# A change to a kernel

A Trainium2 kernel in raw Bass. Each change is traced through the code before it is run; then its result is given, and at the end why.

## The inputs

From the reference program:

~~~python
kernel_name = 'mk_vit_tower_d2_tok_img1024_r4_7f2948'
~~~

The reference program's inputs, by name, type and shape:

~~~text
x: float32 [8, 3, 256, 256]
L0_tok_scharr: float32 [2, 1, 3, 3]
L0_attn_w_qkv: float32 [256, 768]
L0_attn_b_qkv: float32 [768]
L0_attn_w_proj: float32 [256, 256]
L0_attn_b_proj: float32 [256]
L0_ffn_weight: float32 [256, 256]
L1_attn_W_qkv: float32 [768, 256]
L1_attn_b_qkv: float32 [768]
L1_attn_W_proj: float32 [256, 256]
L1_attn_b_proj: float32 [256]
L1_attn_proj_mat: float32 [64, 16]
L1_ffn_clip_x: float32 [1]
L1_ffn_clip_down: float32 [1]
L1_ffn_w_gate: float32 [704, 256]
L1_ffn_w_up: float32 [704, 256]
L1_ffn_w_down: float32 [256, 704]
~~~

## The kernel

This version passes the check below. Parts that the changes do not touch are left out, as marked.

~~~python
from contextlib import ExitStack
import concourse.bass as bass
from concourse import mybir
F32 = mybir.dt.float32
BF16 = mybir.dt.bfloat16
ALU = mybir.AluOpType
ACT = mybir.ActivationFunctionType
AX = mybir.AxisListType
RMAX = bass.bass_isa.ReduceOp.max
RADD = bass.bass_isa.ReduceOp.add
P = 128
IMG, CH, S, D = 8, 3, 256, 256
T = S // P
KC = D // P
NH, HD = 16, 16
NF = 64
VW = 32
SLOTS = NH * VW // P
HID = 704
MC = (HID + P - 1) // P
HLAST = HID - (MC - 1) * P
PARTS = 3
PRODUCTS = 6
STACK = PRODUCTS * HD
AUG = STACK + PARTS
GROUPS = 8
CT = 4
CHUNKS = IMG * T // CT
CTOK = CT * P
GRAY = (0.2989, 0.587, 0.114)
# ... lines 31 to 37 stand in the diff
         "proj0": 0, "turn1": 0, "ternary": 0, "turn2": 1, "q1": 0, "k1": 1, "v1": 0,
         "max1": 0, "kv": 1, "kv_turned": 1, "heads1": 1, "proj1": 1}
def later(b):
    return not (isinstance(b, int) and b == 0)
# ... lines 42 to 50 left out
def first(b):
    return isinstance(b, int) and b == 0
class Buffer:
    def __init__(self, tensor):
        self.tensor, self.note = tensor, None
    def fill(self, pe, i, reader, per, count, lag):
# ... lines 57 to 65 left out
def build(nc, x, scharr, w0, b0, wp0, bp0, wt, w1, b1, wp1, bp1, pm, clip_x, clip_d, wg, wu, wd, out):
    with ExitStack() as ctx:
        def sb(name, shape, dt=F32):
            return ctx.enter_context(nc.sbuf_tensor(name, shape, dt))
# ... lines 70 to 76 left out
        wT = [sb(f"ffn_wt{i}", [P, KC, MC * P], BF16) for i in range(2)]
        wdT = sb("ffn_wdt", [P, MC, D], BF16)
        scale = [sb(f"ffn_scale{i}", [P, MC]) for i in range(2)]
# ... lines 80 to 82 left out
        per_image_layers(nc, x, scharr, w0, b0, wp0, bp0, wt, w1, b1, wp1, bp1, pm, clip_x, clip_d, wg, wu, wd,
                         hall, xall, ident, identb, ones, small, stat, wT, wdT, scale, dcols, sig, xmaxs)
        gated_feed_forward(nc, hall, xall, ident, identb, small, stat, wT, wdT, scale, dcols, sig, xmaxs, out)
def per_image_layers(nc, x, scharr, w0, b0, wp0, bp0, wt, w1, b1, wp1, bp1, pm, clip_x, clip_d, wg, wu, wd,
                     hall, xall, ident, identb, ones, small, stat, wT, wdT, scale, dcols, sig, xmaxs):
    with ExitStack() as ctx:
        def sb(name, shape, dt=F32):
            return ctx.enter_context(nc.sbuf_tensor(name, shape, dt))
        def psum(name, shape, dt=F32):
            return ctx.enter_context(nc.psum_tensor(name, shape, dt))
        def sem(name):
# ... lines 94 to 102 stand in the diff
        bqk = [sb(f"bqk{i}", [P, 4]) for i in range(2)]
        bv = [sb(f"bv{i}", [P, D]) for i in range(2)]
        bproj = [sb(f"bproj{i}", [P, D]) for i in range(2)]
        pms = sb("pms", [AUG, NF], BF16)
        pmf = sb("pmf", [HD, NF])
        pmp = sb("pmp", [HD, PARTS, NF], BF16)
# ... lines 109 to 117 stand in the diff
        mv = [sb(f"mv{i}", [P, T, 2]) for i in range(4)]
        vare = [sb(f"vare{i}", [P, T]) for i in range(4)]
# ... lines 120 to 122 left out
        xt = sb("xt", [P, KC, S])
        qkf = [sb(f"qkf{i}", [P, 4, S]) for i in range(2)]
        parts = [sb(f"parts{i}", [P, PARTS, 4, S], BF16) for i in range(2)]
        qs = [sb(f"qs{i}", [AUG, NH, S], BF16) for i in range(2)]
        ks = [sb(f"ks{i}", [AUG, NH, S], BF16) for i in range(2)]
# ... lines 128 to 132 left out
        mt = [sb(f"mt{i}", [PARTS * NH, S], BF16) for i in range(2)]
        pt = sb("pt", [P, 4, 2, T, S])
        kp = sb("kp", [P, T, NH * NF])
        qp = sb("qp", [P, NH // 2, S])
        kvt = sb("kvt", [P, D])
        kvd = sb("kvd", [P, NH // 2, 2, VW])
        outt = sb("outt", [P, SLOTS * S])
# ... lines 140 to 143 left out
        at = sb("at", [P, KC, S])
# ... lines 145 to 147 left out
        wn = [ptf[:, i * MC * D:(i + 1) * MC * D].rearrange("p (m d) -> p m d", d=D) for i in range(2)]
        wdn = kpf[:, 0:KC * HID].rearrange("p (c n) -> p c n", c=KC)
        wq = [qpb[:, i * MC * D:(i + 1) * MC * D].rearrange("p (m d) -> p m d", d=D) for i in range(2)]
        wdq = outt[:].bitcast(BF16)[:, 0:KC * HID].rearrange("p (c n) -> p c n", c=KC)
        diag = kpf[:, KC * HID:KC * HID + KC * P].rearrange("p (c n) -> p c n", c=KC)
        winv = sb("ffn_winv", [P, 2 * MC + KC])
        dscale = sb("ffn_dscale", [P, KC])
        clip = sb("ffn_clip", [P, 2])
        w_rows = [P] * (MC - 1) + [HLAST]
# ... lines 157 to 164 left out
        def place(name):
            return places[PLACE[name]]
        max_ps = [(heads_out[:, 0, :] if PLACE[n] == 4 else place(n)).bitcast(BF16) for n in ("max0", "max1")]
        taps_in = sem("taps_in")
# ... lines 169 to 176 stand in the diff
        ones_rows = sem("ones_rows")
        bias_scaled = sem("bias_scaled")
# ... lines 179 to 183 left out
        w8_in = sems("w8_in", 3)
# ... lines 185 to 191 left out
        clip_set = sem("clip_set")
        xmax_done = sem("xmax_done")
# ... lines 194 to 200 stand in the diff
        stats = sems("stats", 4)
        aggr = sems("aggr", 4)
# ... lines 203 to 240 left out
        kvt_done = sem("kvt_done")
        kv_ps = sem("kv_ps")
# ... lines 243 to 250 stand in the diff
                sp.dma_start(dst, src).then_inc(s, 16)
            def load_column(dst, src, s):
                sp.dma_start(dst, src, allow_slow_non_contiguous=True).then_inc(s, 16)
            def load_x(b):
# ... lines 255 to 265 stand in the diff
            def stack_part(b, L, pi):
                if pi == 0:
                    sp.wait_ge(high[L], b + 1)
                else:
                    sp.wait_ge(rest[L], b * 3 + (1 + pi))
                for row in ROWS_OF_PART[pi]:
                    stack(L, 0, row, pi)
                for row in ROWS_OF_PART[pi] if L == 1 else KEY_ROWS_OF_PART[pi]:
                    stack(L, 1, row, pi)
            def send_max(b, L):
                sp.wait_ge(mt_done[L], b + 1)
                sp.dma_start(qs[L][STACK:AUG], mt[L][:]).then_inc(mrow_in[L], 16)
            def load_qkv(i, w, bq):
                load(wqkv[i][:], w.rearrange("(c p) n -> p c n", p=P), qkv_in[i])
                load_column(bqk[i][:], bq[0:2 * D].rearrange("(c p) -> p c", p=P), qkv_in[i])
                load(bv[i][:], bq[2 * D:3 * D].rearrange("(a n) -> a n", a=1).to_broadcast([P, D]), qkv_in[i])
            def load_square(i, wp, bp):
# ... lines 283 to 299 stand in the diff
                load(stat[:, 1:2], clip_d.rearrange("(a n) -> a n", a=1).to_broadcast([P, 1]), misc_in)
                load_square(0, wp0, bp0)
                load_qkv(1, w1, b1)
                load_square(1, wp1, bp1)
            def stack_projection():
                sp.wait_ge(pm_split, 5)
                for r, pi in enumerate((0, 0, 0, 1, 1, 2)):
                    load(pms[r:STACK:PRODUCTS], pmp[:, pi, :], pms_in)
            def step(i):
                here = present(i)
                if here[1]:
                    send_max(i + 1, 0)
                if here[0]:
# ... lines 313 to 342 stand in the diff
                               (kvd[:], 0.0), (va[0][:, :, :, HD + 1:VW], 0.0), (va[1][:, :, :, HD + 1:VW], 0.0),
                               (va[0][:, :, :, HD:HD + 1], 1.0), (va[1][:, :, :, HD:HD + 1], 1.0),
                               (mpart[0][:], 0.0), (mpart[1][:], 0.0)):
                g.memset(dst, value).then_inc(consts, 1)
            pool.wait_ge(consts, N_CONST - 2)
            g.affine_select(out=ident[:], in_=ident[:], compare_op=ALU.not_equal, fill=1.0, base=0,
                            pattern=[[-1, P]], channel_multiplier=1).then_inc(consts, 1)
            pool.wait_ge(consts, N_CONST - 1)
            g.tensor_copy(identb[:], ident[:]).then_inc(consts, 1)
            pool.wait_ge(consts, N_CONST)
# ... lines 353 to 356 left out
            def rstd_of(b, k):
                pool.wait_ge(aggr[k], b * 2 + 2)
                g.tensor_tensor(vare[k][:], mv[k][:, :, 1], small[:, 0:2], ALU.add).then_inc(rstd_done[k], 1)
                pool.wait_ge(rstd_done[k], b * 2 + 1)
                g.tensor_tensor(rstd[k][:], vare[k][:], small[:, 2:4], ALU.pow).then_inc(rstd_done[k], 1)
            def add_bias(b, L, tokens_done):
                pool.wait_ge(tokens_done, b + 1)
                if first(b):
                    pool.wait_ge(square_in[L], N_SQUARE[L])
                if later(b):
                    pool.wait_ge(h_add[L], b)
                g.tensor_tensor(hb[L][:], h[2 * L][:], bproj[L][:].unsqueeze(1).to_broadcast([P, T, D]),
                                ALU.add).then_inc(hb_done[L], 1)
# ... lines 370 to 372 left out
            def step(i):
                here = present(i)
                if here[0]:
                    add_bias(i, 0, h0_done)
# ... lines 377 to 385 left out
                if here[1]:
                    if first(i + 1):
                        ternary_mean()
            run_steps(nc.gpsimd, step, 2, 1)
        @block.vector
# ... lines 391 to 412 stand in the diff
                    v.memset(wT[k][:, :, HID:MC * P], 0.0).then_inc(w8_rows, 1)
                v.memset(wdT[HLAST:P, MC - 1, :], 0.0).then_inc(w8_rows, 1)
            def round_weights(k):
                w, q = ((wn[0], wq[0]), (wn[1], wq[1]), (wdn, wdq))[k]
                sc = (scale[0][:], scale[1][:], dscale[:])[k]
                n = KC if k == 2 else MC
                iv = winv[:, k * MC:k * MC + n]
                dve.wait_ge(w8_in[k], 16 if k == 2 else 32)
                if k == 0:
                    dve.wait_ge(w8_rows, 5)
                v.tensor_reduce(sc, w, AX.X, ALU.max, apply_absolute_value=True).then_inc(w8_scaled[k], 1)
                dve.wait_ge(w8_scaled[k], 1)
                v.tensor_scalar(sc, sc, 1.0 / QMAX, None, ALU.mult).then_inc(w8_scaled[k], 1)
                dve.wait_ge(w8_scaled[k], 2)
                v.reciprocal(iv, sc).then_inc(w8_scaled[k], 1)
                dve.wait_ge(w8_scaled[k], 3)
                for m in range(n):
                    v.tensor_scalar(w[:, m, :], w[:, m, :], iv[:, m:m + 1], ROUND, ALU.mult,
                                    ALU.add).then_inc(w8_scaled[k], 1)
                dve.wait_ge(w8_scaled[k], 3 + n)
                v.tensor_scalar(q, w, ROUND, None, ALU.subtract).then_inc(w8_round[k], 1)
                if k == 2:
                    for c in range(KC):
                        v.tensor_scalar(diag[:, c, :], ident[:], dscale[:, c:c + 1], None,
# ... lines 437 to 443 stand in the diff
                dve.wait_ge(gray_done, b * 2 + 1)
                v.scalar_tensor_tensor(gpad[:, :, 1:D + 1], xin[:, 4:6, :], GRAY[2], gray_r[:], ALU.mult,
                                       ALU.add).then_inc(gray_done, 1)
            def tokens(b):
                if first(b):
                    dve.wait_ge(consts, N_CONST)
                dve.wait_ge(edge_abs, b + 1)
                if later(b):
                    dve.wait_ge(hb_done[0], b)
                v.tensor_tensor(h[0][:], edge[:, 0], edge[:, 1], ALU.add).then_inc(h0_done, 1)
            def tokens_of(b, k, t):
                return h[k][:, t, :] if k < 3 else hall[:, b, t * D:(t + 1) * D]
            def norm_stats(b, k):
                src_done = (h0_done, h_add[0], h2_done, h_add[1])[k]
# ... lines 458 to 466 left out
            def norm_apply(b, k):
                dve.wait_ge(rstd_done[k], b * 2 + 2)
                for t in range(T):
                    dst = xn[k][:, t, :] if k < 3 else xall[:, b, t * D:(t + 1) * D]
                    v.tensor_scalar(dst, tokens_of(b, k, t), mv[k][:, t, 0:1], rstd[k][:, t:t + 1], ALU.subtract,
                                    ALU.mult).then_inc(ln_done[k], 1)
# ... lines 473 to 477 left out
            def values(b, L):
                if first(b):
                    dve.wait_ge(qkv_in[L], N_QKV)
# ... lines 481 to 483 left out
                v.tensor_tensor(va[L][:, :, :, 0:HD], src, bias, ALU.add).then_inc(v_done[L], 1)
# ... lines 485 to 515 left out
            def key_max(b, t):
# ... lines 517 to 519 left out
                v.tensor_tensor(kp[:, t, :].rearrange("p (n f) -> p n f", f=NF), feats[t],
                                negk[:, t, :].unsqueeze(2).to_broadcast([P, NH, NF]),
                                ALU.add).then_inc(ksub, 1)
            def key_values(b):
                dve.wait_ge(kv_ps, b + 1)
                src = place("kv_turned")[:, 0:D].rearrange("p (q e) -> p q e", e=VW)
                for a in range(2):
                    rows = slice(NF * a, NF * a + NF)
                    v.tensor_copy(kvd[rows, :, a, :], src[rows]).then_inc(kv_done, 1)
            def normalise(b, L):
# ... lines 530 to 532 left out
                else:
                    v.tensor_scalar(den[:], o_view[:, :, :, HD], DEN_EPS, None, ALU.add).then_inc(den_done, 1)
# ... lines 535 to 537 left out
                v.tensor_tensor(ao[:].rearrange("p t (n e) -> p t n e", e=HD), o_view[:, :, :, 0:HD],
                                rec[L][:].unsqueeze(3).to_broadcast([P, T, NH, HD]),
                                ALU.mult).then_inc(norm_done[L], 1)
            def residual(b, L):
# ... lines 542 to 544 left out
                v.tensor_tensor(dst, place(f"proj{L}").rearrange("p (t d) -> p t d", t=T), hb[L][:], ALU.add).then_inc(h_add[L], 1)
            def ternary_residual(b):
# ... lines 547 to 549 left out
                v.tensor_tensor(h[2][:], place("ternary").rearrange("p (t d) -> p t d", t=T), h[1][:], ALU.add).then_inc(h2_done, 1)
            def scale_key_bias():
                dve.wait_ge(qkv_in[0], N_QKV)
                v.tensor_scalar(bqk[0][:, 2:4], bqk[0][:, 2:4], 0.25, None, ALU.mult).then_inc(bias_scaled, 1)
            def weights():
                dve.wait_ge(clip_exp, 1)
                v.tensor_scalar(clip[:], clip[:], 1.0, None, ALU.add).then_inc(clip_set, 1)
# ... lines 557 to 559 left out
                dve.wait_ge(misc_in, N_MISC)
                v.tensor_scalar(pmf[:], pmf[:], 0.5, None, ALU.mult).then_inc(n, 1)
# ... lines 562 to 569 left out
                dve.wait_ge(square_in[0], N_SQUARE[0])
# ... lines 571 to 574 left out
                v.tensor_scalar(stat[:, 6:7], stat[:, 5:6], 1.0 / (D * D), TERN_EPS, ALU.mult, ALU.max).then_inc(n, 1)
# ... lines 576 to 578 left out
                v.tensor_scalar(wtern[:], wtern[:], stat[:, 7:8], ROUND, ALU.mult, ALU.add).then_inc(n, 1)
# ... lines 580 to 582 left out
                v.tensor_scalar(wtern[:], wtern[:], -1.0, stat[:, 6:7], ALU.max, ALU.mult).then_inc(n, 1)
            def step(i):
# ... lines 585 to 616 left out
                    normalise(i - 2, 1)
                if here[-1]:
                    split_high(i - 1, 1)
# ... lines 620 to 626 stand in the diff
                if here[-2]:
                    residual(i - 2, 1)
# ... lines 629 to 631 left out
                if here[2]:
                    gray(i + 2)
# ... lines 634 to 642 stand in the diff
                    query_max(i - 1, 1)
                    split_max(i - 1, 1)
                if here[0]:
                    normalise(i, 0)
                if here[1]:
                    split_high(i + 1, 0)
# ... lines 649 to 654 stand in the diff
        def _(act):
            a = nc.scalar
            def gray_red(b):
                act.wait_ge(x_in, b * 16 + 16)
                if later(b):
                    act.wait_ge(gray_done, b * 2)
                a.activation(gray_r[:], xin[:, 0:2, :], ACT.Copy, scale=GRAY[0]).then_inc(gray_red_done, 1)
            def edge_maps(b):
# ... lines 663 to 670 stand in the diff
                act.wait_ge(xt_ps[k], b + 1)
                a.activation(xt[:].rearrange("p c s -> p (c s)"), place(f"turn{k}"),
                             ACT.Copy).then_inc(xt_done[k], 1)
            def biased(b, L, qk):
                if first(b) and qk == 0:
                    act.wait_ge(qkv_in[L], N_QKV)
# ... lines 677 to 679 left out
                for c in range(KC):
                    j = 2 * qk + c
                    a.activation(qkf[L][:, j, :], place(f"{'qk'[qk]}{L}")[:, c * S:(c + 1) * S], ACT.Identity,
                                 bias=bqk[L][:, j:j + 1],
                                 scale=0.25 if qk == 1 and L == 0 else 1.0).then_inc(qk_f32[L], 1)
# ... lines 685 to 687 left out
            def max_rows(b, L):
                act.wait_ge(mt_ps[L], b + 1)
                a.activation(mt[L][:], max_ps[L][0:PARTS * NH, 0:S], ACT.Copy).then_inc(mt_done[L], 1)
# ... lines 691 to 705 left out
            def key_values(b):
                act.wait_ge(kvt_ps, b + 1)
                a.activation(kvt[:], place("kv")[:, 0:D], ACT.Copy).then_inc(kvt_done, 1)
            def heads_to_sbuf(b, L):
# ... lines 710 to 718 stand in the diff
                act.wait_ge(w8_ps, 3)
                a.activation(wdT[:, 0:4, :].rearrange("p m d -> p (m d)"), heads_b[:, 0, :],
                             ACT.Copy).then_inc(w8_done, 1)
                a.activation(wdT[:, 4, :], heads_b[:, 1, 0:D], ACT.Copy).then_inc(w8_done, 1)
                a.activation(wdT[0:HLAST, 5, :], heads_b[0:HLAST, 1, D:2 * D], ACT.Copy).then_inc(w8_done, 1)
                act.wait_ge(w8_ps, 4)
                a.activation(dcols[:], bank[0][:, 0:D], ACT.Copy).then_inc(w8_done, 1)
            def heads_turned(b, L):
                act.wait_ge(at_ps[L], b + 1)
                a.activation(at[:].rearrange("p c s -> p (c s)"), place(f"heads{L}"), ACT.Copy).then_inc(at_done[L], 1)
            def step(i):
# ... lines 730 to 740 left out
                if here[-1]:
                    heads_to_sbuf(i - 1, 0)
                if here[0]:
# ... lines 744 to 750 stand in the diff
                    key_exp(i - 2, 0)
                    max_rows(i - 2, 1)
# ... lines 753 to 758 stand in the diff
                    key_values(i - 2)
                    query_exp(i - 2, 0)
# ... lines 761 to 776 left out
        def _(pe):
            mm = nc.tensor.matmul
# ... lines 779 to 782 left out
            def fill(name, i, reader, per, count, lag):
                return buffers[PLACE[name]].fill(pe, i, reader, per, count, lag)
            def turn(src, dst):
                for c in range(KC):
                    for t in range(T):
                        last = tr(dst[:, c * S + t * P:c * S + (t + 1) * P], src[:, t, c * P:(c + 1) * P], ident[:])
                return last
            def conv(i, k, o):
# ... lines 791 to 805 stand in the diff
                dst = fill(f"turn{site}", i, xt_done[site], 1, 1, -k)
                if first(i + k) and site == 0:
                    pe.wait_ge(consts, N_CONST)
                pe.wait_ge(ln_done[site], (i + k) * 2 + 2)
                turn(xn[site], dst).then_inc(xt_ps[site], 1)
            def queries_keys(i, k, L, qk):
                dst = fill(f"{'qk'[qk]}{L}", i, qk_f32[L], 4, 2 * qk + 2, -k)
                if qk == 0:
                    if first(i + k):
                        pe.wait_ge(qkv_in[L], N_QKV)
                    pe.wait_ge(xt_done[2 * L], i + k + 1)
                for c in range(KC):
                    for kc in range(KC):
                        col = (2 * qk + c) * P
                        last = mm(dst[:, c * S:(c + 1) * S], wqkv[L][:, kc, col:col + P], xt[:, kc, :],
                                  start=(kc == 0), stop=(kc == KC - 1))
                last.then_inc(qkv_ps[L], 1)
            def square(dst, lhs, w):
                for t in range(T):
                    for kc in range(KC):
                        last = mm(dst[:, t * D:(t + 1) * D], lhs[:, kc, t * P:(t + 1) * P], w[:, kc, :],
                                  start=(kc == 0), stop=(kc == KC - 1))
                return last
            def value_product(i, k, L):
                dst = fill(f"v{L}", i, v_done[L], 1, 1, -k)
                square(dst, xt, wqkv[L][:, :, 2 * D:3 * D]).then_inc(qkv_ps[L], 1)
            def turn_max(i, k, L):
                b = i + k
                fill(f"max{L}", i, mt_done[L], 1, 1, -k)
                pe.wait_ge(msplit[L], b * 4 + 4)
                for t in range(T):
                    last = tr(max_ps[L][:, t * P:(t + 1) * P],
                              mpart[L][:, t, :, :].rearrange("p a n -> p (a n)"), identb[:])
                last.then_inc(mt_ps[L], 1)
            def row_scores(i, k, groups):
                b = i + k
                if groups[0] == 0:
                    pe.wait_ge(stack_in[0], b * N_STACK + N_STACK)
                for g in groups:
                    t = g // 4
                    dst = scores[g % 2].fill(pe, i, smax[0], GROUPS, g + 1, -k)
                    for j in range(4):
                        n = 4 * (g % 4) + j
                        last = mm(dst[:, j // 2, (j % 2) * S:(j % 2 + 1) * S], qs[0][0:STACK, n, t * P:(t + 1) * P],
                                  ks[0][0:STACK, n, :], start=True, stop=True)
                    last.then_inc(s_ps, 1)
            def attend(i, k, r):
# ... lines 853 to 857 left out
                for kt in range(T):
                    for j in range(4):
                        g = 2 * r + j // 2
                        last = mm(o_slots[VW * j:VW * (j + 1), r, :], va[0][:, kt, 4 * r + j, :],
                                  pt[:, g % 4, j % 2, kt, :], start=(kt == 0), stop=(kt == T - 1))
                last.then_inc(pv_done, 1)
            def column_scores(i, k, groups):
# ... lines 865 to 869 left out
                for g in groups:
                    dst = scores[g % 2].fill(pe, i, exp_done, GROUPS, g + 1, -k)
                    for j in range(2):
                        n = 2 * g + j
                        for kt in range(T):
                            last = mm(dst[:, j, kt * S:(kt + 1) * S], ks[0][0:AUG, n, kt * P:(kt + 1) * P],
                                      qs[0][0:AUG, n, :], start=True, stop=True)
                    last.then_inc(st_ps, 1)
            def turn_heads(i, k, L):
                heads.fill(pe, i, norm_done[L], 1, 1, -k)
                pe.wait_ge(outt_done[L], i + k + 1)
                for t in range(T):
                    for q in range(SLOTS):
                        last = tr(heads_out[:, t, q * P:(q + 1) * P], outt[:, q * S + t * P:q * S + (t + 1) * P],
                                  ident[:])
                last.then_inc(outb_ps[L], 1)
            def features(i, k, qk, t):
                b = i + k
                if qk == 0 and t == 0:
                    pe.wait_ge(stack_in[1], b * N_STACK + N_STACK)
                    if first(b):
                        pe.wait_ge(pms_in, N_PMS)
                src, reader = ((qs[1], smax[1]), (ks[1], ksub))[qk]
                dst = scores[t].fill(pe, i, reader, 2, t + 1, -k)
                for n in range(NH):
                    last = mm(dst[:, n // 8, (n % 8) * NF:(n % 8 + 1) * NF], src[0:STACK, n, t * P:(t + 1) * P],
                              pms[0:STACK, :], start=True, stop=True)
                last.then_inc(f_ps, 1)
            def query_features(i, k, g):
# ... lines 899 to 902 left out
                for q in range(4):
                    for j in range(2):
                        last = mm(dst[NF * j:NF * j + NF, q // 2, (q % 2) * S:(q % 2 + 1) * S], pms[:, :],
                                  qs[1][:, 2 * (4 * g + q) + j, :], start=True, stop=True)
                last.then_inc(qf_ps, 1)
            def key_values(i, k):
# ... lines 909 to 912 left out
                for half in range(2):
                    for a in range(2):
                        col = P * half + NF * a
                        for t in range(T):
                            for j in range(4):
                                n = 2 * (4 * half + j) + a
                                last = mm(dst[VW * j:VW * (j + 1), col:col + NF], va[1][:, t, n, :],
                                          kp[:, t, n * NF:(n + 1) * NF], start=(t == 0), stop=(t == T - 1))
                last.then_inc(kvt_ps, 1)
            def turn_key_values(i, k):
                dst = fill("kv_turned", i, kv_done, 2, 2, -k)
                pe.wait_ge(kvt_done, i + k + 1)
                for half in range(2):
                    last = tr(dst[:, P * half:P * (half + 1)], kvt[:, P * half:P * (half + 1)], ident[:])
                last.then_inc(kv_ps, 1)
            def linear_heads(i, k):
# ... lines 929 to 932 left out
                for p in range(NH // 2):
                    rows = slice(2 * VW * (p % 2), 2 * VW * (p % 2 + 1))
                    last = mm(o_slots[rows, p // 2, :], kvd[:, p].rearrange("k a e -> k (a e)"), qp[:, p, :],
                              start=True, stop=True)
                last.then_inc(o1_ps, 1)
# ... lines 938 to 941 left out
            def project(i, k, L):
# ... lines 943 to 945 left out
                if isinstance(b, int) and b == 0:
                    pe.wait_ge(square_in[L], N_SQUARE[L])
# ... lines 948 to 955 left out
            def turn_weights(i):
                for k in range(2):
                    scores[k].fill(pe, i, w8_done, 0, k + 1, 0)
                    pe.wait_ge(w8_round[k], 1)
                    for kc in range(KC):
                        for m, n in enumerate(w_rows):
                            last = tr(score_b[k][:, kc, m * P:m * P + n], wq[k][0:n, m, kc * P:(kc + 1) * P],
                                      identb[0:n, 0:n])
                    last.then_inc(w8_ps, 1)
                heads.fill(pe, i, w8_done, 0, 5, 0)
                pe.wait_ge(w8_round[2], 1)
                for m, n in enumerate(w_rows):
                    for kc in range(KC):
                        col = (m % 4) * D + kc * P
                        last = tr(heads_b[0:n, m // 4, col:col + P], wdq[:, kc, m * P:m * P + n], identb[:])
                last.then_inc(w8_ps, 1)
                buffers[0].fill(pe, i, w8_done, 0, 6, 0)
                pe.wait_ge(w8_diag, KC)
                for kc in range(KC):
                    last = mm(bank[0][:, kc * P:(kc + 1) * P], ones[:], diag[:, kc, :], start=True, stop=True)
                last.then_inc(w8_ps, 1)
            def step(i):
# ... lines 978 to 997 left out
                    queries_keys(i, 0, 0, 1)
                if here[-1]:
# ... lines 1000 to 1007 stand in the diff
                    turn_normalised(i, -1, 0)
                if here[-2]:
# ... lines 1010 to 1013 left out
                    conv(i, 1, 0)
                if here[-2]:
# ... lines 1016 to 1021 stand in the diff
                    turn_tokens(i, -1, 1)
                if here[-2]:
# ... lines 1024 to 1052 left out
                    column_scores(i, 0, (0, 1))
                if here[-2]:
# ... lines 1055 to 1061 stand in the diff
        def sb(name, shape, dt=F32):
            return ctx.enter_context(nc.sbuf_tensor(name, shape, dt))
        def psum(name, shape, dt=F32):
            return ctx.enter_context(nc.psum_tensor(name, shape, dt))
        def sem(name):
            return ctx.enter_context(nc.semaphore(name))
        HALF = MC // 2 * CTOK
        GU = 3
        POOL_UNITS = (1,4)
        DVE_UNITS = tuple(m for m in range(MC) if m not in POOL_UNITS)
# ... lines 1072 to 1074 left out
        scale_x = [sb(f"ffn_scale_x{i}", [P, MC]) for i in range(2)]
# ... lines 1076 to 1083 left out
        hid = sb("hid", [P, CHUNKS, MC * CTOK])
# ... lines 1085 to 1123 left out
        def _(sp):
            def store(b):
                sp.wait_ge(out_done, b + 1)
# ... lines 1127 to 1130 left out
            sp.wait_ge(stored, 16 * IMG)
        @block.gpsimd
        def _(pool):
            g = nc.gpsimd
            def hidden(c):
                for j, m in enumerate(POOL_UNITS):
                    pool.wait_ge(up_copied, c * NPU + (j + 1))
                    g.tensor_tensor(hid[:, c, m * CTOK:(m + 1) * CTOK], pool_gate[:, j, :], pool_up[:, j, :],
                                    ALU.mult).then_inc(pool_hid, 1)
# ... lines 1140 to 1142 left out
            for b in range(IMG):
                pool.wait_ge(scaled, b + 1)
                g.tensor_tensor(hres[:, b, :], tmp[:, b % 2].rearrange("p t d -> p (t d)"), hres[:, b, :],
                                ALU.add).then_inc(out_done, 1)
        @block.scalar
        def _(act):
# ... lines 1149 to 1152 left out
            def hidden(c, between=None):
                for m in range(MC):
                    if between and m in between:
                        copy_turned(between[m])
                    act.wait_ge(gu_ps, c * MC + (m + 1))
                    if m in POOL_UNITS:
# ... lines 1159 to 1161 left out
                        a.activation(pool_gate[:, j, :], gu[m % GU][:, 0, :], ACT.Silu,
                                     scale=scale_x[0][:, m:m + 1]).then_inc(pool_silu, 1)
                        a.activation(pool_up[:, j, :], gu[m % GU][:, 1, :], ACT.Copy,
                                     scale=scale_x[1][:, m:m + 1]).then_inc(up_copied, 1)
                    else:
                        a.activation(act_gate[:, m % GU, :], gu[m % GU][:, 0, :], ACT.Silu,
                                     scale=scale_x[0][:, m:m + 1]).then_inc(silu, 1)
# ... lines 1169 to 1184 left out
        def _(dve):
            v = nc.vector
            def scales(k):
# ... lines 1188 to 1190 left out
                v.tensor_scalar(stat[:, 16 + k:17 + k], stat[:, 10 + k:11 + k], sig[:, k:k + 1], 1.0 / QMAX,
                                ALU.mult, ALU.mult).then_inc(stat_set, 1)
# ... lines 1193 to 1197 left out
            def round_input(c):
                v.tensor_scalar(yx[:], x_chunks[:, c, :], stat[:, 14:15], ROUND, ALU.mult, ALU.add).then_inc(x_round, 1)
# ... lines 1200 to 1205 left out
            for i in range(2):
                v.tensor_scalar(scale_x[i][:], scale[i][:], stat[:, 16:17], None, ALU.mult).then_inc(x_scales, 1)
# ... lines 1208 to 1217 left out
            def hidden(c, between=None):
                for j, m in enumerate(DVE_UNITS):
# ... lines 1220 to 1226 left out
                    v.scalar_tensor_tensor(hid[:, c, m * CTOK:(m + 1) * CTOK], gu[m % GU][:, 1, :],
                                           scale_x[1][:, m:m + 1], act_gate[:, m % GU, :], ALU.mult,
                                           ALU.mult).then_inc(hid_done, 1)
# ... lines 1230 to 1267 left out
        def _(pe):
            mm = nc.tensor.matmul
            tr = nc.tensor.transpose
            def turn_input(c):
# ... lines 1272 to 1274 left out
                for kc in range(KC):
                    for t in range(CT):
                        last = tr(turned_ps[c % 2][:, kc * CTOK + t * P:kc * CTOK + (t + 1) * P],
# ... lines 1278 to 1284 left out
            def hidden(c, first=False):
                for m in range(MC):
# ... lines 1287 to 1292 left out
                    for i in range(2):
                        for kc in range(KC):
                            last = mm(gu[m % GU][:, i, :], wT[i][:, kc, m * P:(m + 1) * P],
                                      xqT[:, c, kc * CTOK:(kc + 1) * CTOK], start=(kc == 0), stop=(kc == KC - 1))
                    last.then_inc(gu_ps, 1)
            def output(c):
                pe.wait_ge(hq_done, c * 2 + 2)
                for j in range(2):
                    if c >= 2:
                        pe.wait_ge(scaled, c * 2 + (j - 3))
                    for t in range(2):
                        for m in range(MC):
                            last = mm(down_of[c % 2][j][:, t * D:(t + 1) * D],
# ... lines 1306 to 1346 left out
~~~

## The check

Each version is built for the chip and then run in the instruction-level simulator with its race detector on. The run must end, and the outputs must be finite and agree with the reference within bounds. A version can fail by a data race, a semaphore race, a deadlock, NaN or inf, wrong values, a read of memory that it has not written, or a refusal by the build. The simulator fills memory that was never written with NaN and refuses most reads of bytes that still belong to an earlier tile.

## Change 1, to the kernel above

~~~diff
--- before.py
+++ after.py
@@ -31,7 +31,10 @@
 LN_EPS, TERN_EPS, FEAT_EPS, DEN_EPS = 1e-5, 1e-5, 1e-4, 1e-6
 QMAX = 127.0
 ROUND = 1.5 * 2.0 ** 23
-N_STACK, N_HALO = 16 * 12, 16 * 2
+N_STACK, N_COLS = 16 * 12, 16 * 5
+STRIP = 32
+STRIPS = S // STRIP
+CONV_ROWS = 3 * STRIP + 6
 ROWS_OF_PART = ((0, 3, 5), (1, 4), (2,))
 KEY_ROWS_OF_PART = ((0, 1, 2), (3, 4), (5,))
 PLACE = {"edges": 4, "turn0": 1, "q0": 1, "k0": 0, "v0": 1, "max0": 0, "heads0": 0,
@@ -94,9 +97,10 @@
             return ctx.enter_context(nc.semaphore(name))
         def sems(name, n):
             return [sem(f"{name}{i}") for i in range(n)]
-        taps = sb("taps", [P, 18])
-        band = sb("band", [P, 2, 3, P])
-        halo_w = sb("halo_w", [6, 2, P])
+        taps = sb("taps", [3 * STRIP, 6])
+        wconv = sb("wconv", [CONV_ROWS, 2, STRIP])
+        diagonals = sb("diagonals", [3 * STRIP, 3, STRIP + 2])
+        diagonal = sb("diagonal", [3 * STRIP, STRIP + 2])
         wqkv = [sb(f"wqkv{i}", [P, KC, 3 * D]) for i in range(2)]
         wproj = [sb(f"wproj{i}", [P, KC, D]) for i in range(2)]
         wtern = sb("wtern", [P, KC, D])
@@ -109,9 +113,10 @@
         pmr = sb("pmr", [HD, NF])
         xin = sb("xin", [P, CH * T, D])
         gpad = sb("gpad", [P, T, D + 2])
-        halo = sb("halo", [6, T, D])
-        edge = sb("edge", [P, 2, T, D])
-        shift = edge[:].rearrange("p o t d -> p (o t d)")[:, 0:2 * P + 2]
+        columns = sb("columns", [P, STRIPS, D])
+        padded = nc.dram_tensor("padded_gray", (S + 2, D + 2), F32, kind="Internal").ap()
+        edge = columns[:, 0:2 * T].rearrange("p (o t) d -> p o t d", o=2)
+        zeros = columns[0:2].rearrange("p n d -> p (n d)")[:, 0:D + 2]
         h = [sb(f"h{i}", [P, T, D]) for i in range(3)]
         hb = [sb(f"hb{i}", [P, T, D]) for i in range(2)]
         bst = [sb(f"bst{i}", [P, T, 6]) for i in range(4)]
@@ -169,8 +174,10 @@
         qkv_in = sems("qkv_in", 2)
         square_in = sems("square_in", 2)
         misc_in = sem("misc_in")
-        halo_zeros = sem("halo_zeros")
-        shift_set = sem("shift_set")
+        taps_zeros = sem("taps_zeros")
+        row_zeros = sem("row_zeros")
+        rows_in = sem("rows_in")
+        diagonal_set = sem("diagonal_set")
         pad_zeros = sem("pad_zeros")
         consts = sem("consts")
         bands = sem("bands")
@@ -194,7 +201,8 @@
         x_in = sem("x_in")
         gray_red_done = sem("gray_red_done")
         gray_done = sem("gray_done")
-        halo_in = sem("halo_in")
+        padded_out = sem("padded_out")
+        columns_in = sem("columns_in")
         conv_ps = sem("conv_ps")
         edge_abs = sem("edge_abs")
         h0_done = sem("h0_done")
@@ -243,8 +251,8 @@
         kv_done = sem("kv_done")
         o1_ps = sem("o1_ps")
         block = ctx.enter_context(nc.Block())
-        N_CONST, N_TAPS, N_QKV, N_SQUARE, N_MISC, N_PMS = 16, 16 * 5, 16 * 3, (16 * 3, 16 * 2), 16 * 3, 16 * 6
-        BANDS = 20
+        N_CONST, N_TAPS, N_QKV, N_SQUARE, N_MISC, N_PMS = 16, 16 * 7, 16 * 3, (16 * 3, 16 * 2), 16 * 3, 16 * 6
+        BANDS = 6
         @block.sync
         def _(sp):
             def load(dst, src, s):
@@ -255,11 +263,22 @@
                 if later(b):
                     sp.wait_ge(gray_done, b * 2)
                 sp.dma_start(xin[:], x[b].rearrange("c (t p) w -> p (c t) w", p=P)).then_inc(x_in, 16)
-            def send_halo(b):
+            def write_padded(b):
                 sp.wait_ge(gray_done, b * 2 + 2)
-                for t, row in ((0, gpad[0:1, 1, 0:D]), (1, gpad[P - 1:P, 0, 0:D])):
-                    shifted = bass.AP(row.tensor, row.offset, [list(row.ap[0]), [1, 3], [1, D]])
-                    sp.dma_start(halo[3 * t:3 * t + 3, t, :], shifted).then_inc(halo_in, 16)
+                sp.dma_start(padded[1:S + 1].rearrange("(t p) c -> p t c", p=P), gpad[:]).then_inc(padded_out, 16)
+            def read_columns(b):
+                sp.wait_ge(padded_out, b * 16 + 16)
+                if first(b):
+                    sp.wait_ge(rows_in, 16)
+                for dx in range(3):
+                    strips = padded[1:S + 1, dx:dx + D].rearrange("(n r) c -> r n c", r=STRIP)
+                    sp.dma_start(columns[STRIP * dx:STRIP * dx + STRIP], strips).then_inc(columns_in, 16)
+                for k in range(2):
+                    edge_row = padded[k * (STRIP + 1):k * (STRIP + 1) + 1, 0:D]
+                    shifted = bass.AP(edge_row.tensor, edge_row.offset,
+                                      [[1, 3], [STRIP * (D + 2), STRIPS], [1, D]])
+                    row = 3 * STRIP + 3 * k
+                    sp.dma_start(columns[row:row + 3], shifted).then_inc(columns_in, 16)
             def stack(L, qk, row, pi):
                 dst = (qs, ks)[qk][L][row:STACK:PRODUCTS].rearrange("d (n c) s -> d n (c s)", c=2)
                 sp.dma_start(dst, parts[L][:, pi, 2 * qk:2 * qk + 2, :].rearrange("p c s -> p (c s)")).then_inc(stack_in[L], 16)
@@ -283,17 +302,22 @@
                 load(wproj[i][:], wp.rearrange("(c p) n -> p c n", p=P), square_in[i])
                 load(bproj[i][:], bp.rearrange("(a n) -> a n", a=1).to_broadcast([P, D]), square_in[i])
             load_x(0)
-            load(taps[:], scharr.rearrange("(a o) i y x -> a (o i y x)", a=1).to_broadcast([P, 18]), taps_in)
-            sp.wait_ge(halo_zeros, 1)
+            sp.wait_ge(row_zeros, 1)
+            load(padded[0:S + 2:S + 1], zeros, rows_in)
+            for dx in range(3):
+                tap = scharr[:, 0, :, dx]
+                column = bass.AP(tap.tensor, tap.offset, [[0, STRIP], [9, 2], [3, 3]])
+                load_column(taps[STRIP * dx:STRIP * dx + STRIP].rearrange("p (o y) -> p o y", o=2), column, taps_in)
+            sp.wait_ge(taps_zeros, 1)
             for o in range(2):
-                load_column(halo_w[0:3, o, P - 1:P], scharr[o, 0, 2].rearrange("(x a) -> x a", a=1), taps_in)
-                load_column(halo_w[3:6, o, 0:1], scharr[o, 0, 0].rearrange("(x a) -> x a", a=1), taps_in)
-            load_qkv(0, w0, b0)
-            for k, w in enumerate((wg, wu)):
-                load(wn[k][:, 0:MC - 1, :], w[0:(MC - 1) * P].rearrange("(m p) d -> p m d", p=P), w8_in[k])
-                load(wn[k][0:HLAST, MC - 1, :], w[(MC - 1) * P:HID], w8_in[k])
-            load(wdn, wd.rearrange("(c p) n -> p c n", p=P), w8_in[2])
+                for k, (dy, m) in enumerate(((0, 0), (2, STRIP - 1))):
+                    row = 3 * STRIP + 3 * k
+                    load_column(wconv[row:row + 3, o, m:m + 1], scharr[o, 0, dy].rearrange("(x a) -> x a", a=1), taps_in)
             def rest_of_weights():
+                for k, w in enumerate((wg, wu)):
+                    load(wn[k][:, 0:MC - 1, :], w[0:(MC - 1) * P].rearrange("(m p) d -> p m d", p=P), w8_in[k])
+                    load(wn[k][0:HLAST, MC - 1, :], w[(MC - 1) * P:HID], w8_in[k])
+                load(wdn, wd.rearrange("(c p) n -> p c n", p=P), w8_in[2])
                 load(wtern[:], wt.rearrange("(c p) n -> p c n", p=P), square_in[0])
                 load(pmf[:], pm, misc_in)
                 load(stat[:, 0:1], clip_x.rearrange("(a n) -> a n", a=1).to_broadcast([P, 1]), misc_in)
@@ -313,30 +337,41 @@
                     for pi in range(PARTS):
                         stack_part(i, 1, pi)
                 if here[3]:
-                    send_halo(i + 3)
+                    write_padded(i + 3)
                     if first(i + 3):
-                        rest_of_weights()
+                        read_columns(i + 3)
+                        load_qkv(0, w0, b0)
                 if here[4]:
                     if not first(i + 4):
                         load_x(i + 4)
+                    if here[3] and first(i + 3):
+                        rest_of_weights()
                 if here[2]:
                     for pi in range(PARTS):
                         stack_part(i + 2, 0, pi)
-                    if first(i + 2):
-                        stack_projection()
+                if here[3]:
+                    if not first(i + 3):
+                        read_columns(i + 3)
+                if here[2] and first(i + 2):
+                    stack_projection()
                 if here[0]:
                     send_max(i, 1)
             run_steps(nc.sync, step, 0, 4)
         @block.gpsimd
         def _(pool):
             g = nc.gpsimd
-            g.memset(halo_w[:], 0.0).then_inc(halo_zeros, 1)
-            g.memset(shift, 0.0).then_inc(shift_set, 1)
+            g.memset(zeros, 0.0).then_inc(row_zeros, 1)
+            g.memset(wconv[:], 0.0).then_inc(taps_zeros, 1)
+            g.memset(diagonals[:], 0.0).then_inc(diagonal_set, 1)
             g.memset(gpad[:], 0.0).then_inc(pad_zeros, 1)
-            g.memset(halo[:], 0.0).then_inc(pad_zeros, 1)
-            pool.wait_ge(shift_set, 1)
-            g.affine_select(out=shift, in_=shift, compare_op=ALU.not_equal, fill=1.0, base=P,
-                            pattern=[[-1, 2 * P + 2]], channel_multiplier=1).then_inc(shift_set, 1)
+            pool.wait_ge(diagonal_set, 1)
+            g.affine_select(out=diagonals[:], in_=diagonals[:], compare_op=ALU.not_equal, fill=1.0, base=1,
+                            pattern=[[-STRIP, 3], [-1, STRIP + 2]], channel_multiplier=1).then_inc(diagonal_set, 1)
+            pool.wait_ge(diagonal_set, 2)
+            for dx in range(3):
+                rows = slice(STRIP * dx, STRIP * dx + STRIP)
+                g.tensor_copy(diagonal[rows], diagonals[rows, dx, :]).then_inc(diagonal_set, 1)
+                pool.wait_ge(diagonal_set, dx + 3)
             for dst, value in ((ident[:], 0.0), (small[:, 0:2], LN_EPS),
                                (small[:, 2:4], -0.5), (small[:, 4:5], FEAT_EPS), (small[:, 5:6], ROUND),
                                (small[:, 6:7], -ROUND), (ones[:], 1.0),
@@ -391,22 +426,18 @@
         def _(dve):
             v = nc.vector
             def make_bands():
-                dve.wait_ge(shift_set, 2)
+                dve.wait_ge(diagonal_set, 5)
+                dve.wait_ge(taps_zeros, 1)
                 dve.wait_ge(taps_in, N_TAPS)
-                v.tensor_scalar(taps[:], taps[:], 0.5, None, ALU.mult).then_inc(bands, 1)
-                v.tensor_scalar(halo_w[:], halo_w[:], 0.5, None, ALU.mult).then_inc(bands, 1)
-                dve.wait_ge(bands, 2)
                 for dy in range(3):
                     for o in range(2):
-                        for dx in range(3):
-                            tap = taps[:, 9 * o + 3 * dy + dx:9 * o + 3 * dy + dx + 1]
-                            mask = shift[:, P - 1 + dy:2 * P - 1 + dy]
-                            if dy == 0:
-                                v.tensor_scalar(band[:, o, dx, :], mask, tap, None, ALU.mult).then_inc(bands, 1)
-                            else:
-                                v.scalar_tensor_tensor(band[:, o, dx, :], mask, tap, band[:, o, dx, :],
-                                                       ALU.mult, ALU.add).then_inc(bands, 1)
-                    dve.wait_ge(bands, 2 + 6 * (dy + 1))
+                        tap = taps[:, 3 * o + dy:3 * o + dy + 1]
+                        band, mask = wconv[0:3 * STRIP, o, :], diagonal[:, dy:dy + STRIP]
+                        if dy == 0:
+                            v.tensor_scalar(band, mask, tap, None, ALU.mult).then_inc(bands, 1)
+                        else:
+                            v.scalar_tensor_tensor(band, mask, tap, band, ALU.mult, ALU.add).then_inc(bands, 1)
+                    dve.wait_ge(bands, 2 * (dy + 1))
             def empty_rows():
                 for k in range(2):
                     v.memset(wn[k][HLAST:P, MC - 1, :], 1.0).then_inc(w8_rows, 1)
@@ -437,7 +468,9 @@
                                         ALU.mult).then_inc(w8_diag, 1)
             def gray(b):
                 if first(b):
-                    dve.wait_ge(pad_zeros, 2)
+                    dve.wait_ge(pad_zeros, 1)
+                if later(b):
+                    dve.wait_ge(padded_out, b * 16)
                 dve.wait_ge(gray_red_done, b + 1)
                 v.scalar_tensor_tensor(gray_r[:], xin[:, 2:4, :], GRAY[1], gray_r[:], ALU.mult,
                                        ALU.add).then_inc(gray_done, 1)
@@ -620,7 +653,8 @@
                 if here[1]:
                     norm_apply(i + 1, 0)
                     if first(i + 1):
-                        round_weights(2)
+                        empty_rows()
+                        round_weights(0)
                 if here[-1]:
                     split_middle(i - 1, 1)
                     split_low(i - 1, 1)
@@ -634,9 +668,6 @@
                     if first(i + 2):
                         make_bands()
                         scale_key_bias()
-                        empty_rows()
-                        round_weights(0)
-                        round_weights(1)
                 if here[-1]:
                     values(i - 1, 1)
                     query_max(i - 1, 0)
@@ -649,6 +680,8 @@
                     split_middle(i + 1, 0)
                     split_low(i + 1, 0)
                     if first(i + 1):
+                        round_weights(1)
+                        round_weights(2)
                         weights()
             run_steps(nc.vector, step, 2, 2)
         @block.scalar
@@ -663,8 +696,8 @@
                 if later(b):
                     act.wait_ge(h0_done, b)
                 act.wait_ge(conv_ps, b + 1)
-                a.activation(edge[:].rearrange("p o t d -> p o (t d)"), place("edges")[:, :, :],
-                             ACT.Abs).then_inc(edge_abs, 1)
+                a.activation(edge.rearrange("p o t d -> p o (t d)"), place("edges")[:, :, :],
+                             ACT.Abs, scale=0.5).then_inc(edge_abs, 1)
             def turned(b, k):
                 if first(b) and k == 0:
                     act.wait_ge(consts, N_CONST)
@@ -710,9 +743,10 @@
                 act.wait_ge(pv_done if L == 0 else o1_ps, b * 4 + 4 if L == 0 else b + 1)
                 a.activation(outt[:], heads_out[:, :, :].rearrange("p a s -> p (a s)"),
                              ACT.Copy).then_inc(outt_done[L], 1)
-            def turned_weights():
+            def clip_exponents():
                 act.wait_ge(misc_in, N_MISC)
                 a.activation(clip[:], stat[:, 0:2], ACT.Exp, scale=-1.0).then_inc(clip_exp, 1)
+            def turned_weights():
                 for k in range(2):
                     act.wait_ge(w8_ps, k + 1)
                     a.activation(wT[k][:, :, 0:HID], score_b[k][:, :, 0:HID], ACT.Copy).then_inc(w8_done, 1)
@@ -744,7 +778,7 @@
                     biased(i, 0, 1)
                     high_parts(i, 0)
                     if first(i):
-                        turned_weights()
+                        clip_exponents()
                 if here[-1]:
                     heads_turned(i - 1, 0)
                 if here[-2]:
@@ -753,6 +787,8 @@
                     key_exp(i - 2, 1)
                 if here[1]:
                     edge_maps(i + 1)
+                if here[0] and first(i):
+                    turned_weights()
                 if here[-1]:
                     turned(i - 1, 1)
                 if here[-2]:
@@ -791,15 +827,14 @@
                 b, edges = i + k, place("edges")
                 if o == 0:
                     fill("edges", i, edge_abs, 1, 1, -k)
-                    pe.wait_ge(gray_done, b * 2 + 2)
-                    pe.wait_ge(halo_in, b * N_HALO + N_HALO)
-                for dx in range(3):
-                    last = mm(edges[:, o, :], band[:, o, dx, :], gpad[:, :, dx:dx + D], start=(dx == 0),
-                              stop=(dx == 2))
-                    if dx == 0:
-                        for t, rows in ((0, slice(P - 32, P)), (1, slice(0, 32))):
-                            mm(edges[rows, o, t * D:(t + 1) * D], halo_w[:, o, rows], halo[:, t, :],
-                               start=False, stop=False)
+                    pe.wait_ge(columns_in, b * N_COLS + N_COLS)
+                    if first(b):
+                        pe.wait_ge(taps_in, N_TAPS)
+                        pe.wait_ge(bands, BANDS)
+                for n in range(STRIPS):
+                    q, t = n % 4, n // 4
+                    last = mm(edges[STRIP * q:STRIP * (q + 1), o, t * D:(t + 1) * D], wconv[:, o, :], columns[0:CONV_ROWS, n, :],
+                              start=True, stop=True)
                 if o == 1:
                     last.then_inc(conv_ps, 1)
             def turn_tokens(i, k, site):
@@ -1000,8 +1035,6 @@
                     turn_heads(i, -1, 0)
                 if here[0]:
                     value_product(i, 0, 0)
-                    if first(i):
-                        turn_weights(i)
                 if here[-2]:
                     features(i, -2, 1, 0)
                 if here[-1]:
@@ -1016,6 +1049,8 @@
                     turn_max(i, -2, 1)
                 if here[1]:
                     conv(i, 1, 1)
+                if here[0] and first(i):
+                    turn_weights(i)
                 if here[0]:
                     row_scores(i, 0, (0, 1))
                 if here[-1]:
@@ -1055,7 +1090,6 @@
                     project(i, -2, 1)
                 for buffer in buffers:
                     buffer.next_step()
-            pe.wait_ge(bands, BANDS)
             run_steps(nc.tensor, step, 2, 1)
 def gated_feed_forward(nc, hres, xall, ident, identb, small, stat, wT, wdT, scale, dcols, sig, xmaxs, out):
     with ExitStack() as ctx:
~~~

### Trace

1. Hunks in order.
 - Constants: N_STACK kept, N_COLS=80, STRIP=32, STRIPS=8, CONV_ROWS=102.
 - SBUF: `taps` [96,6], `wconv` [102,2,32], `diagonals` [96,3,34], `diagonal` [96,34]; `band`, `halo_w` and `halo` go. `columns` [128,8,256]; `edge` and `zeros` become views of it; DRAM `padded` [258,258].
 - Semaphores: `taps_zeros`, `row_zeros`, `rows_in`, `diagonal_set`, `padded_out`, `columns_in` replace `halo_zeros`, `shift_set`, `halo_in`. N_TAPS=112, BANDS=6.
 - SP: `write_padded`, `read_columns`, new tap loads; `load_qkv(0)` and the FFN weight loads move; the step is reordered.
 - Pool: memsets and mask building.
 - DVE: `make_bands`, waits in `gray`, `round_weights` and `empty_rows` moved.
 - ACT: Abs scale 0.5; `clip_exponents` split from `turned_weights`, which moves after `edge_maps`.
 - PE: `conv` over strips, `turn_weights` moved after `conv(i, 1, 1)`, initial wait on `bands` moved.

2. Space. Old bytes per partition: 72+3072+1024+2048+4096 = 10312. New: 24+256+408+136+8192 = 9016. It shrinks.

3. Mask. The select fills 1 where `1 + p - 32*dx - j == 0`, so on rows 32dx+r, j = r+1 (1..32, inside 34). `diagonal_set` goes 1 (memset), 2 (select), 3, 4, 5 (copies); Pool waits 1, 2, then 3, 4, 5; DVE waits 5. The copies start at partitions 0, 32, 64. `mask = diagonal[:, dy:dy + STRIP]` is 1 where m+dy = r+1, so r = m+dy-1. Highest slice is 2:34, in range.

4. Taps. The source AP `[[0, STRIP], [9, 2], [3, 3]]` starts at dx, so `taps[32dx+r, 3o+dy]` = scharr[o,0,dy,dx]. Three such loads plus four single-column loads make 7 × 16 = 112 = N_TAPS. The four write `wconv` rows 96..101 after `taps_zeros`. DVE writes only `wconv[0:96]` after `taps_zeros` and the full `taps_in`. Bands: 2 increments per dy with waits 2, 4, 6, so each in-place add follows its predecessor; total 6 = BANDS. The operands all start at partition 0, so the Trainium skill's quadrant hazard for two SBUF inputs does not arise.

5. Does strip arithmetic give the same convolution? columns[32dx+r, n] = padded[1+32n+r, dx:dx+256]. With r = m+dy-1 this is padded row 32n+m+dy, correct. Missing cases are dy=0, m=0 (row 32n) and dy=2, m=31 (row 32n+33). The edge AP starts at row 0 or 33 and steps 32 rows for n, one element for dx, matching the `(0, 0)` and `(2, STRIP - 1)` columns of `wconv`. Last address: row 33+224=257, column 2+255=257, the final element. Output n=5: q=1, t=1, partitions 32..63, rows 160..191 = 128+32+m. Correct. The factor 0.5 moves into `ACT.Abs, scale=0.5`, which the activation applies before Abs.

6. PE legality. lhsT [102,32], rhs [102,256], output 32 partitions at 0/32/64/96 and 256 fp32 in bank o. `start=True` for t=1 clears bits of the same bank and quadrant where t=0 already finished; the PSUM page states that bits, not data, are cleared, and nothing accumulates later. Column tiles at 96 match the partition start. The 102 moving rows are all written by the five DMAs. Closed.

7. Padding rows. Pool clears `zeros` (258 elements on partitions 0 and 1), SP waits `row_zeros`, and `padded[0:S + 2:S + 1]` names rows 0 and 257. `read_columns(0)` waits `rows_in` 16 before overwriting `columns`. Side columns 0 and 257 of `gpad` come from the memset, which `gray(0)` awaits with `pad_zeros` 1. DRAM rows 1..256 are written and awaited through `padded_out`. The DMA page requires a full semaphore wait between dependent DMAs; b*16+16 provides it.

8. Question: does `read_columns(b)` overwrite `edge` or columns still in use? `edge` aliases n=0..3. Chain for b=1: SP has waited `gray_done` 4. On DVE `gray(1)` is in step -1 after `norm_apply(0, 0)`, which waits `rstd_done`; Pool produced that after `aggr`. The stats lines are partly left out, but `src_done` for k=0 is `h0_done`, whose `tokens(0)` waited `edge_abs` 1, which waited `conv_ps` 1, on the last matmul. So edge readers, PE readers and earlier columns DMAs are finished. The same chain orders `write_padded(1)` after the DRAM reads of image 0. ACT's write of `edge` waits `conv_ps`, covering both o. Middle b=4: identical with 10, 5, 5.

9. `gpad` reuse: `gray(b)` waits `padded_out` b*16, i.e. store b-1 landed. Counters: one store per image; the five column DMAs are awaited at 80(b+1), and the next image's increments follow conv(b). No wait can be met by a different set of increments.

10. Start-up deadlock? SP step -3: `write_padded(0)` waits gray_done 2; DVE's `gray(0)` precedes `make_bands` and `scale_key_bias`, needing only x, ACT and the memset. Then SP issues columns, qkv, `load_x(1)` (gray_done 2 met) and the FFN loads without a further wait on DVE. `scale_key_bias` gets qkv; `round_weights(0)` in DVE step -1 gets `w8_in`. Pool's ordering does not enter.

11. Step 0. `conv(1)` needs `read_columns(1)` at SP step -2, behind `stack_part(0, 0)`. That needs the splits at DVE step -1, which need `biased(0)` and `high_parts`, on ACT before `edge_maps(1)`, and on PE `queries_keys(0)`, before conv. The extra DVE work there needs only loaded weights; `weights()` needs `clip_exp`, issued by ACT before `edge_maps`. Had `clip_exponents` stayed inside the moved block, it would come later; the split avoids that dependence. `stack_projection` now comes after `read_columns`, so it does not delay conv.

12. `turn_weights` after conv(1,1): `heads.fill` now follows the edges occupant, noted `edge_abs` 2. ACT runs `edge_maps(1)` before `turned_weights`, so that wait is met. Buffer 0 was last noted by v0; values(0,0) had to run before ACT's earlier `turned_weights` position could finish, so it needs nothing from ACT beyond it. max0 needs row scores, hence comes after. w8_done still counts 1, 2, 5, 6.

13. Aliases: `wn` lies in `pt`, `wq` in `qp`, `wdn` and `diag` in `kp`, `wdq` in `outt`. The first exponentials of image 0 follow column scores, after `turn_weights` on PE has waited all `w8_round`. heads_to_sbuf(0,0) and the layer-1 maps come later. DVE reads `ident` after `tokens(0)` waited consts. Closed.

14. Steady state: SP step j reads columns j+3 after `stack_part(j+2, 0)`. Its producers end DVE step j+1, needing from PE step j+2 only work that stands before conv(j+3). No cycle. The left-out waits in `stack`'s producers are not altered.

15. Weighing: no fault was found. The riskiest access is the columns DMA over the `edge` alias, closed by `sp.wait_ge(gray_done, b * 2 + 2)` behind DVE's `norm_apply`. Residual doubt is in left-out lines, chiefly the buffer bookkeeping and the internal DRAM tensor. The forecast is a pass.

Verdict before the run: it passes the check (chance of passing: 85 in 100).

### Result

The version passed the check. It also gave the right result on a Trainium2 chip.

## Why change 1 passed

A near version failed with a data race:

~~~text
RaceCondition: Serialization hazard (Pool instruction with Q7 core 0 writing SBUF partitions 32-47 then Pool instruction with Q7 core 2 writing SBUF partitions 32-47): the earlier instruction is Pool instruction #12 and engine Pool is only synchronized with Pool instructions through #10 when the current instruction issues; two Q7 cores both reading, or both writing, the same 16 SBUF partitions at the same time can corrupt data and hang the Pool engine (seen on trn2 hardware). Make the Pool engine wait for the earlier instruction's completion before it issues the current one.
Earlier instruction:
[cut]
~~~

From that version to this one (the hunks that bear on the fault; 5 others are left out):

~~~diff
--- before.py
+++ after.py
@@ -376,4 +372,5 @@
                 rows = slice(STRIP * dx, STRIP * dx + STRIP)
                 g.tensor_copy(diagonal[rows], diagonals[rows, dx, :]).then_inc(diagonal_set, 1)
+                pool.wait_ge(diagonal_set, dx + 3)
             for dst, value in ((ident[:], 0.0), (small[:, 0:2], LN_EPS),
                                (small[:, 2:4], -0.5), (small[:, 4:5], FEAT_EPS), (small[:, 5:6], ROUND),
~~~

The likeliest breaking point was the Pool prologue. Each copy `g.tensor_copy(diagonal[rows], diagonals[rows, dx, :])` starts at partition 0, 32 or 64. Q7 cores are counted from the operand's start, so the `dx = 1` copy has core 0 writing partitions 32-47. The memset of `ident[:]`, which follows the three copies, starts at 0 and gives 32-47 to core 2. The GPSIMD page says that consecutive Pool instructions are no barrier between cores; the rule that two cores must not both write the same 16 partitions at once comes from the message.

The near version lacked `pool.wait_ge(diagonal_set, dx + 3)`. Its message names core 0, then core 2, both writing 32-47, with Pool synchronized only through #10. The pair is likely the `dx = 1` copy as #12 and the `ident` memset; #10 then fits the affine select that the wait for 2 covers. Different tensors do not help, since partitions are what count.

With the line, the count is 3, 4, 5 after the copies, and the wait for 5 holds the memset until all three have finished. The copies do not clash with each other: their partitions are disjoint. Before them, the wait for 2 covers the select. In the old kernel the printed prologue operands all start at partition 0, so each core kept its own partitions.

The trace in hindsight. The forecast was right. Step 3 recounts the deciding waits ("then 3, 4, 5") and the starts "0, 32, 64", but never maps cores to partitions, so the main risk was closed only by its counts; step 15 names another access as riskiest.

Step 10 is false: "Pool's ordering does not enter"; SP waits `row_zeros`, and DVE waits `pad_zeros` and `diagonal_set` 5. Step 12 is false: "Buffer 0 was last noted by v0"; `PLACE` gives `"v0": 1` and `"k0": 0`. Step 8 miscounts its middle case, "10, 5, 5": at b=4 the chain that protects image 3 is `gray_done` 10, `edge_abs` 4 and `conv_ps` 4, as b=1 rests on 4, 1 and 1.

Steps 8, 12 and 13 rested partly on left-out lines: the stats waits, the buffer bookkeeping and the flat views. The pass settles the doubts about that bookkeeping and the internal DRAM tensor for this run.

To carry over. When a change adds Pool compute instructions that start at different partitions, count the Q7 cores from each start and require a completion wait or an explicit drain before another core makes the same kind of access (both reading, or both writing) to the same 16 partitions, even in another tensor.
